# A change to a kernel

A Trainium2 kernel in raw Bass. Each change is traced through the code before it is run; then its result is given, and at the end why.

## The inputs

From the reference program:

~~~python
kernel_name = 'mk_flamingo_gated_d2_seqx_r8_e08ac3'
~~~

The reference program's inputs, by name, type and shape:

~~~text
x: float32 [16, 64, 256]
ctx_2048: float32 [16, 64, 256]
mask_Bx1xSxS_fk0: float32 [16, 1, 64, 64]
g_xattn: float32 [2]
g_ffn: float32 [2]
L0_xattn_Wq: float32 [256, 256]
L0_xattn_Wk: float32 [256, 256]
L0_xattn_Wv: float32 [256, 256]
L0_xattn_Wo: float32 [256, 256]
L0_xattn_gate: float32 [1, 32, 1, 1]
L0_ffn_wg: float32 [256, 8]
L0_ffn_W: float32 [8, 256, 256]
L0_ffn_b: float32 [8, 256]
L1_xattn_w: float32 [256]
L1_xattn_u: float32 [256]
L1_ffn_w_gate: float32 [8, 256]
L1_ffn_w1: float32 [8, 704, 256]
L1_ffn_w2: float32 [8, 256, 704]
L1_ffn_w3: float32 [8, 704, 256]
~~~

## The kernel

This version passes the check below. Parts that the changes do not touch are left out, as marked.

~~~python
import math
from contextlib import ExitStack
import concourse.bass as bass
from concourse import mybir
F32 = mybir.dt.float32
F32R = mybir.dt.float32r
I32 = mybir.dt.int32
BF16 = mybir.dt.bfloat16
ALU = mybir.AluOpType
ACT = mybir.ActivationFunctionType
AX = mybir.AxisListType
B, S, HID, H = 16, 64, 256, 32
D = HID // H
P = 128
BT = 2
NT = B // BT
T1 = NT - 2
KT = HID // P
# ... lines 19 to 22 left out
NE = 8
# ... lines 24 to 28 left out
C_ID = 0
C_COSQ, C_SINQ, C_COSK, C_SINK = 128, 136, 144, 152
C_HM = 160
C_EV = 168
C_ONE = 176
C_TRI = C_ONE + 128
C_POS = C_TRI + 128
# ... lines 36 to 44 left out
C_TT1 = C_SEG1 + T1 * 8
C_FULL = C_TT1 + 2 * T1
# ... lines 47 to 55 stand in the diff
Q_IN, LUT_MIN, Q_OUT = 128.0, -128.0, 65536.0
def build(nc, A, out, H4):
# ... lines 58 to 60 left out
    out_rows = out[0:B * S, :].rearrange("(t p) h -> p t h", p=P)
    H4_rows = H4.rearrange("(t p) h -> p t h", p=P)
    w_rows = A["w"].rearrange("e p n -> p e n")
    ctx = ExitStack()
    with ctx:
# ... lines 66 to 72 stand in the diff
            return front.enter_context(nc.sbuf_tensor(name, shape, dt))
        def mid(name, shape, dt=F32):
            return middle.enter_context(nc.sbuf_tensor(name, shape, dt))
        def at(name, shape, dt=F32):
            return attn.enter_context(nc.sbuf_tensor(name, shape, dt, side="right"))
        def late(name, shape, dt=F32):
            return ctx.enter_context(nc.sbuf_tensor(name, shape, dt, side="right"))
        def sem(name):
            return ctx.enter_context(nc.semaphore(name))
        def bank(name):
            return ctx.enter_context(nc.psum_tensor(name, [P, 512], F32))
        LG = keep("LG", [P, NT, NE])
        CN = keep("CN", [P, C_N])
# ... lines 86 to 92 stand in the diff
        onesb = keep("onesb", [P, P], BF16)
        idb = keep("idb", [P, P], BF16)
# ... lines 95 to 97 left out
        ident = CN[:, C_ID:C_ID + P]
# ... lines 99 to 171 left out
        front.close()
        middle.close()
# ... lines 174 to 180 stand in the diff
        sc = keep("sc", [P, NT, NE])
        key = keep("key", [P, NT, NE])
# ... lines 183 to 191 left out
        ex = keep("ex", [P, 4, NE])
# ... lines 193 to 211 left out
        gi = keep("gi", [P, N2], I32)
        so = keep("so", [P, N2])
        si = keep("si", [P, N2], I32)
        ejc = keep("ejc", [1, N2, NE])
        ejs = keep("ejs", [1, N2])
# ... lines 217 to 223 stand in the diff
        pos1 = keep("pos1", [P, TOPK * T1], BF16)
        valw1 = keep("valw1", [P, TOPK * T1, 3, N1], BF16)
        table1 = keep("table1", [P, 2, N1])
        tw1 = keep("tw1", [P, N1])
# ... lines 228 to 238 stand in the diff
        ld_const, ld_x0, ld_x, ld_gate, ld_proj, ld_attn, ld_ffn = (sem(n) for n in ("ld_const", "ld_x0", "ld_x", "ld_gate", "ld_proj", "ld_attn", "ld_ffn"))
        zeroed, mrow_zero, half_in, prep, prep_act = sem("zeroed"), sem("mrow_zero"), sem("half_in"), sem("prep"), sem("prep_act")
        ln_sync = [sem(f"ln{i}_sync") for i in range(4)]
        gate_step = sem("gate_step")
        held = sem("held")
        ln_eps = [sem(f"ln{i}_eps") for i in range(4)]
        ln_stat = [sem(f"ln{i}_stat") for i in range(4)]
        ln_rstd = [sem(f"ln{i}_rstd") for i in range(4)]
        ln_done = [sem(f"ln{i}_done") for i in range(4)]
        hnT, hc_self, hc_ctx = sem("hnT"), sem("hc_self"), sem("hc_ctx")
        q_in, k_in = sem("q_in"), sem("k_in")
        q_mm, kv_mm, q_rot, k_rot, v_in = sem("q_mm"), sem("kv_mm"), sem("q_rot"), sem("k_rot"), sem("v_in")
        qT, kT, q_hi, k_hi, q_lo, k_lo = sem("qT"), sem("kT"), sem("q_hi"), sem("k_hi"), sem("q_lo"), sem("k_lo")
        qx, mk_in = sem("qx"), sem("mk_in")
        s_mm, s_max, mT, m_hi, m_lo, m_row = sem("s_mm"), sem("s_max"), sem("mT"), sem("m_hi"), sem("m_lo"), sem("m_row")
        t_mm, p_exp, pv_mm, o_in, ao_in = sem("t_mm"), sem("p_exp"), sem("pv_mm"), sem("o_in"), sem("ao_in")
        aoT_mm, aoT_in, wo_mm, x1_in = sem("aoT_mm"), sem("aoT_in"), sem("wo_mm"), sem("x1_in")
        h2T_mm, h2T_in, lg_mm, l_max, l_exp, comb_in = (sem(n) for n in ("h2T_mm", "h2T_in", "lg_mm", "l_max", "l_exp", "comb_in"))
        combT_mm, combT_in, e_mm, e_add = sem("combT_mm"), sem("combT_in"), sem("e_mm"), sem("e_add")
        h3T_mm, kk_in, arg_in, dec_exp, ev_in = sem("h3T_mm"), sem("kk_in"), sem("arg_in"), sem("dec_exp"), sem("ev_in")
# ... lines 259 to 265 stand in the diff
        route_step, rk_mm, tb_mm, route, e_of = sem("route_step"), sem("rk_mm"), sem("tb_mm"), sem("route"), sem("e_of")
        nd_mul, nd_sum = sem("nd_mul"), sem("nd_sum")
        w0_hi, w0_lo, h2_hi, h2_lo = sem("w0_hi"), sem("w0_lo"), sem("h2_hi"), sem("h2_lo")
        used_in, val_in, oh_in = sem("used_in"), sem("val_in"), sem("oh_in")
        routeb, valw_in, tw_mm, wts_in = sem("routeb"), sem("valw_in"), sem("tw_mm"), sem("wts_in")
        idx_cp, xT_mm, xT_in, up_mm, silu, h_in = (sem(n) for n in ("idx_cp", "xT_mm", "xT_in", "up_mm", "silu", "h_in"))
        gathered = [sem(f"gathered{i}") for i in range(2)]
        hT_mm, hT_in_a, hT_in_v, y_mm, y_sc, added, idx_cp2 = (sem(n) for n in ("hT_mm", "hT_in_a", "hT_in_v", "y_mm", "y_sc", "added", "idx_cp2"))
        block = ctx.enter_context(nc.Block())
        def after(eng, s, t, per, n):
            if isinstance(t, int):
                if t * per + n > 0:
                    eng.wait_ge(s, t * per + n)
            else:
                eng.wait_ge(s, t * per + n)
# ... lines 281 to 314 left out
        def _(sp):
# ... lines 316 to 324 left out
            sp.dma_start(wc[:, :], A["wdec"]).then_inc(ld_ffn, 16)
            sp.dma_start(uc[:, :], A["u"]).then_inc(ld_ffn, 16)
            sp.dma_start(b0[:, :], A["b"]).then_inc(ld_ffn, 16)
            sp.dma_start(wg0[:, :, :], A["wg"].rearrange("(c p) n -> p c n", p=P)).then_inc(ld_ffn, 16)
            sp.dma_start(wg1[:, :, :], A["wgateT"].rearrange("(c p) n -> p c n", p=P)).then_inc(ld_ffn, 16)
            for c, e, n, raw in w0_raw:
                sp.dma_start(raw, A["WT"][e:e + n, c * P:(c + 1) * P, :].rearrange("e p n -> p e n")).then_inc(ld_ffn, 16)
            sp.wait_ge(mrow_zero, 1)
            def shift_rows(t):
                after(sp, m_lo, t, 1, 1)
                after(sp, t_mm, t - 1, 8, 8)
                for b in range(BT):
                    for hl in range(2):
                        for s in range(2):
                            r = 2 * hl + s
# ... lines 340 to 346 stand in the diff
                after(sp, ln_done[3], u, 1, 1)
                sp.dma_start(H4_rows[:, u, :], h4[par][:, :]).then_inc(h4_out, 16)
            def tile(t, par, prev2, prev, nxt):
                shift_rows(t)
# ... lines 351 to 393 stand in the diff
        def _(pool):
            pool.memset(mhalf[:, :], -0.5).then_inc(half_in, 1)
# ... lines 396 to 402 left out
            def ctx_of(t):
                after(pool, kv_mm, t - 1, BT, BT)
                for c in range(KT):
                    pool.tensor_copy(HC[:, c, :, S:P], CT[:, c, bass.ts(t, P)].rearrange("p (b k) -> p b k", b=BT)).then_inc(hc_ctx, 1)
# ... lines 407 to 447 left out
            def gather(j, par):
                after(pool, xT_mm, j - 2, 1, 1)
                if isinstance(j, int) and j < N1:
                    pool.sem_inc(held, 1)
                    pool.indirect_dma_start(xg[par][:, :], None, H4[0:T1 * P, :], bass.IndirectOffsetOnAxis(ap=gi1[:, j:j + 1], axis=0)).then_inc(gathered[par], 16)
                elif isinstance(j, int) and j == N1:
                    pool.sem_inc(held, 1)
                    pool.indirect_dma_start(xg[par][:, :], None, H4, bass.IndirectOffsetOnAxis(ap=gi[:, 0:1], axis=0)).then_inc(gathered[par], 16)
                else:
                    pool.tensor_copy(idx_in[par][:, :], gi[:, bass.ts(j - N1, 1)]).then_inc(idx_cp, 1)
# ... lines 458 to 464 stand in the diff
                else:
                    pool.tensor_copy(idx_out[:, :], si[:, bass.ts(j - N1, 1)]).then_inc(idx_cp2, 1)
                    after(pool, idx_cp2, j - N1, 1, 1)
# ... lines 468 to 474 stand in the diff
            gather(0, 0)
            gather(1, 1)
# ... lines 477 to 479 left out
            gather(2, 0)
            wkv_sums(pool, NT - 2)
# ... lines 482 to 512 stand in the diff
                return act.activation(dst, src, ACT.Copy, scale=scale)
            act.dma_start(gts[:, 0:4], A["gates"].partition_broadcast(P)).then_inc(ld_gate, 16)
# ... lines 515 to 518 left out
            def evac_hn(t):
                after(act, hnT, t, 1, 1)
                after(act, kv_mm, t - 1, BT, BT)
                copy(HC[:, :, :, 0:S], ba[:, 0:KT * P].rearrange("p (c b s) -> p c b s", c=KT, b=BT)).then_inc(hc_self, 1)
            def evac_q(t):
                after(act, q_mm, t, 1, 1)
                after(act, q_rot, t - 1, 1, 1)
                copy(qw[:, :], bb[:, 0:HID]).then_inc(q_in, 1)
# ... lines 527 to 540 left out
            def spread(t, par):
                after(act, q_lo, t, 1, 1)
                after(act, t_mm, t - 2, 8, 8)
                for h in range(HG):
                    act.activation(Qx[par][:, :, :, h, :], qs[:, :, :, :].bitcast(F32), ACT.Copy,
                                   scale=CN[:, C_HM + h:C_HM + h + 1]).then_inc(qx, 1)
# ... lines 547 to 592 left out
            def decay(u):
                after(act, arg_in, u, 1, 1)
                act.activation(EX[:, :, :, :], AR[:, 0, :, :, :], ACT.Exp).then_inc(dec_exp, 1)
                for i in range(2):
                    act.activation(VE[:, i, 1, :, :].rearrange("p (c b) s -> p c (b s)", c=KT), AR[:, 1, i, :, :], ACT.Exp,
                                   scale=-1.0).then_inc(dec_exp, 1)
            def evac_h4(u, o=bs[1]):
                after(act, h4T_mm, u, 1, 1)
                copy(h4T[:, :, :], o[:, 0:KT * P].rearrange("p (c n) -> p c n", c=KT)).then_inc(h4T_in, 1)
            def store_x(u):
                act.wait_ge(x3_in, u + 1)
                act.dma_start(out_rows[:, u, :], X[:, u, :]).then_inc(x_late, 16)
            def store_h4(u):
                act.wait_ge(ln_done[3], u + 1)
                act.dma_start(H4_rows[:, u, :], h4[u % 2][:, :]).then_inc(h4_late, 16)
            def router(u, o=bs[1]):
                after(act, rl_mm, u, 1, 1)
                copy(LG[:, u, :], o[:, HID:HID + NE]).then_inc(rl_in, 1)
# ... lines 611 to 620 left out
            def tile(t, par, prev2, prev, nxt):
# ... lines 622 to 657 left out
                attend(t, 3)
# ... lines 659 to 748 stand in the diff
            dve.memset(Op[:, :, 0:1], NEG_INF).then_inc(zeroed, 1)
            dve.memset(PQ[:, :, :, 0:1], 0.0).then_inc(zeroed, 1)
            def ln_stats(n, t):
                dve.sem_inc(held, 1)
                dve.bn_stats(st[:, n, :], X[:, t, :]).then_inc(ln_sync[n], 1)
# ... lines 754 to 756 left out
            def ln_apply(n, t, par=0):
                if n < 3:
                    after(dve, (hnT, h2T_mm, h3T_mm)[n], t - 1, 1, 1)
                after(dve, ln_rstd[n], t, 1, 1)
                after(dve, ln_stat[n], t, 1, 1)
                dve.tensor_scalar((hn, h2, h3, h4[par])[n][:, :], X[:, t, :], mv[:, n, 0:1], rstd[:, n, 1:2],
                                  ALU.subtract, ALU.mult).then_inc(ln_done[n], 1)
# ... lines 764 to 889 left out
            def wkv_inverse(u):
                link = Chain(dve, inverse, u, 1)
                after(dve, nd_sum, u, 2, 2)
                link(dve.reciprocal(ND[:, 1, :, :], ND[:, 1, :, :]))
                link.end()
            def wkv_out(u):
                dve.tensor_tensor(yy[:, :, :], flat(ND[:, 0, :, :]), flat(ND[:, 1, :, :]), ALU.mult).then_inc(y_in, 1)
            def residual3(u, o=bs[1]):
                after(dve, yT_mm, u, 1, 1)
                dve.scalar_tensor_tensor(X[:, u, :], o[:, 0:HID], tg[:, 2:3], X[:, u, :], ALU.mult, ALU.add).then_inc(x3_in, 1)
                after(dve, x3_in, u, 1, 1)
            n_r = [0]
            def step(ins):
                n_r[0] += 1
                ins.then_inc(route_step, 1)
                dve.wait_ge(route_step, n_r[0])
            def cols(ap, n, k):
                return ap.rearrange("p (n o) -> p n o", o=1).to_broadcast([P, n, k])
            def rows(ap, n, k):
# ... lines 909 to 955 left out
            def early_rows():
                dve.tensor_scalar(val1[:, :, 0, :], val1[:, :, 2, :], CN[:, C_TOK:C_TOK + 1], None, ALU.mult).then_inc(val1_in, 1)
                dve.tensor_tensor(val1[:, :, 1, :], val1[:, :, 2, :], cols(ttb1[:, :], TOPK * T1, N1), ALU.mult).then_inc(val1_in, 1)
                for q in range(3):
                    h = slice(4 * q, 4 * q + 4)
                    dve.tensor_tensor(ohp[:, h, :], rows(posb[:, :], 4, P), cols(pos1[:, h], 4, P), ALU.is_equal).then_inc(oh1_in, 1)
# ... lines 962 to 999 left out
            def early_weights_in():
# ... lines 1001 to 1004 left out
                dve.tensor_tensor(tb1[:, :], tw1[:, :], w3[:, 2, :], ALU.add).then_inc(wts1_in, 1)
            def ranks():
                dve.wait_ge(rk_mm, 1)
                count = bt[0][:, 0:NE]
                within = bt[0][:, P:P + NE * NT].rearrange("p (e t) -> p e t", e=NE)
# ... lines 1010 to 1016 stand in the diff
                step(ins)
                step(dve.tensor_reduce(slot[:, :], tmp[:, :, :, :].rearrange("p k t e -> p (k t) e"), AX.X, ALU.add))
                step(dve.tensor_scalar(jb[:, :], slot[:, :], (P - 1) / 2, 1.0 / P, ALU.subtract, ALU.mult))
                step(dve.tensor_scalar(jt[:, :], jb[:, :], ROUND, ROUND, ALU.add, ALU.subtract))
                dve.scalar_tensor_tensor(pos[:, :], jt[:, :], -float(P), slot[:, :], ALU.mult, ALU.add)
                step(dve.tensor_tensor(val[:, :, 2, :], rows(CN[:, C_POS:C_POS + N2], TOPK * NT, N2), cols(jt[:, :], TOPK * NT, N2), ALU.is_equal))
                dve.tensor_scalar(val[:, :, 0, :], val[:, :, 2, :], CN[:, C_TOK:C_TOK + 1], None, ALU.mult).then_inc(val_in, 1)
                dve.tensor_tensor(val[:, :, 1, :], val[:, :, 2, :], cols(ttb[:, :], TOPK * NT, N2), ALU.mult).then_inc(val_in, 1)
            def rows_of():
                for q in range(4):
                    h = slice(4 * q, 4 * q + 4)
                    dve.tensor_tensor(ohp[:, h, :], rows(posb[:, :], 4, P), cols(pos[:, h], 4, P), ALU.is_equal).then_inc(oh_in, 1)
            def tables():
                dve.wait_ge(tb_mm, 1)
                step(dve.tensor_copy(table[:, :, :], bt[1][:, 0:3 * N2].rearrange("p (k j) -> p k j", k=3)))
                dve.scalar_tensor_tensor(gi[:, :], table[:, 1, :], float(P), table[:, 0, :], ALU.mult, ALU.add).then_inc(route, 1)
                step(dve.scalar_tensor_tensor(tok[:, :], table[:, 1, :], float(P), table[:, 0, :], ALU.mult, ALU.add))
# ... lines 1034 to 1043 stand in the diff
                                      cols(wp[:, k, :, :].rearrange("p c t -> p (c t)"), TOPK * NT, N2), ALU.mult).then_inc(valw_in, 1)
            def late_weights_in():
                dve.wait_ge(tw_mm, 1)
                w3 = bt[0][:, 0:3 * N2].rearrange("p (k j) -> p k j", k=3)
                step(dve.tensor_copy(tw[:, :], w3[:, 0, :]))
                step(dve.tensor_tensor(tw[:, :], tw[:, :], w3[:, 1, :], ALU.add))
                dve.tensor_tensor(tb[:, :], tw[:, :], w3[:, 2, :], ALU.add).then_inc(wts_in, 1)
            def h_turned(j):
# ... lines 1052 to 1062 stand in the diff
            dve.wait_ge(zeroed, 6)
            for i in range(2):
# ... lines 1065 to 1067 left out
            dve.tensor_tensor(Idup[:, 0:S], CN[:, C_ID:C_ID + S], CN[:, C_ID + S:C_ID + P], ALU.add).then_inc(prep, 1)
            dve.tensor_tensor(Idup[:, S:P], CN[:, C_ID:C_ID + S], CN[:, C_ID + S:C_ID + P], ALU.add).then_inc(prep, 1)
            dve.tensor_copy(Lm[:, :], CN[:, C_ONE:C_ONE + P]).then_inc(prep, 1)
            dve.tensor_copy(posb[:, :], CN[:, C_POS:C_POS + P]).then_inc(routeb, 1)
            dve.tensor_copy(trib[:, :], CN[:, C_TRI:C_TRI + P]).then_inc(routeb, 1)
            dve.tensor_copy(ttb[:, :], CN[:, C_TT:C_TT + TOPK * NT]).then_inc(routeb, 1)
            dve.tensor_copy(ttb1[:, :], CN[:, C_TT1:C_TT1 + TOPK * T1]).then_inc(routeb, 1)
            dve.tensor_copy(idb[:, :], ident).then_inc(routeb, 1)
# ... lines 1076 to 1162 left out
            dve.memset(hh[:, I:IT * P], 0.0).then_inc(zr, 1)
            dve.wait_ge(zr, 2)
# ... lines 1165 to 1168 left out
            ln_apply(1, u)
            looked_up(0, T1)
# ... lines 1171 to 1176 stand in the diff
            mix(u, 1)
            split(0, T1)
# ... lines 1179 to 1183 left out
            early_weights_in()
            h_turned(0)
# ... lines 1186 to 1234 stand in the diff
            pe.wait_ge(ld_const, 16)
            def transposed(dst, src, done):
                for c in range(KT):
                    ins = pe.transpose(dst[:, c * P:(c + 1) * P], src[:, c * P:(c + 1) * P], ident)
# ... lines 1239 to 1390 left out
            def turn_h4(u, par, o=bs[1]):
                after(pe, ln_done[3], u, 1, 1)
                transposed(o, h4[par], h4T_mm)
            def router_logits(u, o=bs[1]):
                after(pe, h4T_in, u, 1, 1)
                for c in range(KT):
                    ins = pe.matmul(o[:, HID:HID + NE], h4T[:, c, :], wg1[:, c, :], start=(c == 0), stop=(c == KT - 1))
                ins.then_inc(rl_mm, 1)
# ... lines 1399 to 1438 left out
            def late_weights():
                pe.wait_ge(valw_in, 3)
                for i in range(TOPK * NT):
# ... lines 1442 to 1472 stand in the diff
                    o = bb if i < 4 else bc
                    ins = pe.transpose(o[:, (i % 4) * P:(i % 4 + 1) * P], hh[:, i * P:(i + 1) * P], ident)
# ... lines 1475 to 1497 stand in the diff
            for b in range(BT):
# ... lines 1499 to 1569 left out
            turn_heads(u, False, bt[1])
            output(u)
            after(pe, o_in, u, G, G)
# ... lines 1573 to 1582 stand in the diff
                experts0(u, n)
            after(pe, xT_in, 1, 1, 1)
            bias0(u)
            pe.wait_ge(route1, 1)
            turn_h(0)
# ... lines 1588 to 1640 stand in the diff
def constants():
    import numpy as np
    c = np.zeros((P, C_N), np.float32)
    c[:, C_ID:C_ID + P] = np.eye(P)
# ... lines 1645 to 1649 left out
    scale = np.float32(1 / math.sqrt(D))
# ... lines 1651 to 1675 left out
def kernel(x, ctx_2048, mask_Bx1xSxS_fk0, g_xattn, g_ffn, L0_xattn_Wq, L0_xattn_Wk, L0_xattn_Wv, L0_xattn_Wo,
# ... lines 1677 to 1683 left out
    arrays = {
        "x": f(x), "ctxT": f(np.asarray(ctx_2048).reshape(B * S, HID).T), "mask": f(mask_Bx1xSxS_fk0), "const": constants(),
        "Wq": f(L0_xattn_Wq), "Wkv": f(np.concatenate([L0_xattn_Wk, L0_xattn_Wv], 1)), "Wo": f(L0_xattn_Wo),
        "gates": f(np.stack([gx[0], gf[0], gx[1], gf[1]])), "head_gate": f(np.asarray(L0_xattn_gate).reshape(-1)),
# ... lines 1688 to 1695 stand in the diff
    nc = bacc.Bacc("TRN2", target_bir_lowering=False, num_devices=1)
    A = {n: nc.dram_tensor(f"in_{n}", a.shape, mybir.dt.from_np(a.dtype), kind="ExternalInput").ap() for n, a in arrays.items()}
    out = nc.dram_tensor("out_x", (B * S + P, HID), F32, kind="ExternalOutput").ap()
    H4 = nc.dram_tensor("normed", (B * S, HID), F32, kind="Internal").ap()
# ... lines 1700 to 1702 left out
~~~

## The check

Each version is built for the chip and then run in the instruction-level simulator with its race detector on. The run must end, and the outputs must be finite and agree with the reference within bounds. A version can fail by a data race, a semaphore race, a deadlock, NaN or inf, wrong values, a read of memory that it has not written, or a refusal by the build. The simulator fills memory that was never written with NaN and refuses most reads of bytes that still belong to an earlier tile.

## Change 1, to the kernel above

~~~diff
--- before.py
+++ after.py
@@ -47,9 +47,11 @@
 C_N = C_FULL + 8
 TOPK = 2
 I = 704
-IH = I // 2
+CHUNKS = ((0, 256), (256, 256), (512, I - 512))
+NC = len(CHUNKS)
+W13 = KT * 2 * I
 IT = -(-I // P)
-WE = KT * 4 * IH + IT * HID
+WE = W13 + IT * HID
 N1 = -(-(T1 * P * TOPK - NE * (P - 1)) // P)
 N2 = (B * S * TOPK - N1 * P + NE * (P - 1)) // P
 NJ = N1 + N2
@@ -66,7 +68,6 @@
         front = ExitStack()
         middle = ExitStack()
         attn = ExitStack()
-        early = ExitStack()
         def keep(name, shape, dt=F32):
             return ctx.enter_context(nc.sbuf_tensor(name, shape, dt))
         def sb(name, shape, dt=F32):
@@ -86,7 +87,7 @@
         tg = keep("tg", [P, 4])
         idx_in = [keep(f"idx_in{i}", [P, 1], I32) for i in range(2)]
         idx_out = keep("idx_out", [P, 1], I32)
-        ys = keep("ys", [P, HID])
+        ys = [keep(f"ys{i}", [P, HID]) for i in range(2)]
         X = keep("X", [P, NT, HID])
         posb = keep("posb", [P, P], BF16)
         trib = keep("trib", [P, P], BF16)
@@ -174,7 +175,9 @@
         attn.close()
         xg = [keep(f"xg{i}", [P, HID]) for i in range(2)]
         xgT = keep("xgT", [P, KT, P])
-        sg = keep("sg", [P, 2, IH])
+        xh = keep("xh", [P, KT, P], F32R)
+        xl = keep("xl", [P, KT, P], F32R)
+        sg = keep("sg", [P, I])
         hh = keep("hh", [P, IT * P])
         hT = keep("hT", [P, IT, P])
         li = keep("li", [P, NT, NE], I32)
@@ -217,7 +220,6 @@
         ej = keep("ej", [1, N2], I32)
         tb1 = keep("tb1", [P, N1])
         gi1 = keep("gi1", [P, N1], I32)
-        e2 = [keep(f"e2{i}", [P, IT, HID]) for i in range(2)]
         used1 = keep("used1", [P, NE, T1], BF16)
         upto1 = keep("upto1", [P, NE, T1], BF16)
         stay1 = keep("stay1", [P, NE, T1])
@@ -228,11 +230,11 @@
         ejc1 = ejc[:, 0:N1, :]
         ejs1 = keep("ejs1", [1, N1])
         ej1 = keep("ej1", [1, N1], I32)
-        e13 = [keep("e130", [P, KT, 4, IH]), early.enter_context(nc.sbuf_tensor("e131", [P, KT, 4, IH], F32))]
-        early.close()
-        wr_all = late("wr_all", [P, NE, WE])
-        w13 = wr_all[:, :, 0:KT * 4 * IH].rearrange("p e (c q n) -> p e c q n", c=KT, q=4)
-        w2 = wr_all[:, :, KT * 4 * IH:WE].rearrange("p e (i n) -> p e i n", i=IT)
+        w13 = [keep(f"up{i}", [P, KT, 2 * I]) for i in range(2)]
+        wh, wl = [None, None], [None, None]
+        for i in (1, 0):
+            wh[i], wl[i] = keep(f"wh{i}", [P, KT, 2 * I], F32R), keep(f"wl{i}", [P, KT, 2 * I], F32R)
+        w2 = late("w2", [P, NE, IT, HID])
         bs = [bank(f"bank_s{i}") for i in range(2)]
         bt = [bank(f"bank_t{i}") for i in range(2)]
         bo, ba, bb, bc = bank("bank_o"), bank("bank_a"), bank("bank_b"), bank("bank_c")
@@ -259,7 +261,8 @@
         y_in, yT_mm, x3_in = sem("y_in"), sem("yT_mm"), sem("x3_in")
         h4T_mm, h4T_in, rl_mm, rl_in, x_out = sem("h4T_mm"), sem("h4T_in"), sem("rl_mm"), sem("rl_in"), sem("x_out")
         rope_step, heads_step, mix_step, wkv_step, inverse, mk_hi = (sem(n) for n in ("rope_step", "heads_step", "mix_step", "wkv_step", "inverse", "mk_hi"))
-        ld_w, ld_e13, ld_e2 = sem("ld_w"), [sem(f"ld_e13{i}") for i in range(2)], [sem(f"ld_e2{i}") for i in range(2)]
+        ld_w2, ld_w13 = sem("ld_w2"), [sem(f"ld_w13{i}") for i in range(2)]
+        w_hi, w_lo, x_hi, x_lo = sem("w_hi"), sem("w_lo"), sem("x_hi"), sem("x_lo")
         h4_out, h4_late, x_late, z_out, zr = sem("h4_out"), sem("h4_late"), sem("x_late"), sem("z_out"), sem("zr")
         used1_in, rk1_mm, val1_in, oh1_in, tb1_mm, route1, e1_of = (sem(n) for n in ("used1_in", "rk1_mm", "val1_in", "oh1_in", "tb1_mm", "route1", "e1_of"))
         valw1_in, tw1_mm, wts1_in = sem("valw1_in"), sem("tw1_mm"), sem("wts1_in")
@@ -340,7 +343,7 @@
                             sp.dma_start(mrow[r:r + 1, b, :].rearrange("o (g x) -> o g x", x=P).bitcast(F32),
                                          mhl[32 * b + 16 * s:32 * b + 16 * s + 16, hl, :].bitcast(F32)).then_inc(m_row, 16)
             sp.wait_ge(zr, 1)
-            sp.dma_start(out[B * S:B * S + P, :], ys[:, :]).then_inc(z_out, 16)
+            sp.dma_start(out[B * S:B * S + P, :], ys[0][:, :]).then_inc(z_out, 16)
             def store(u, par):
                 after(sp, x3_in, u, 1, 1)
                 sp.dma_start(out_rows[:, u, :], X[:, u, :]).then_inc(x_out, 16)
@@ -351,43 +354,33 @@
                 if prev2:
                     store(t - 2, par)
             over_tiles(sp, tile)
+            def stream(j, par, e):
+                sp.dma_start(w13[par][:, :, :].rearrange("p c n -> p (c n)"),
+                             w_rows[:, bass.ts(e, 1), 0:W13].rearrange("p o n -> p (o n)")).then_inc(ld_w13[par], 16)
             def early13(j):
                 if j == 0:
                     sp.wait_ge(e1_of, 1)
                 e = sp.value_load(ej1[0:1, j:j + 1], min_val=0, max_val=NE - 1)
-                after(sp, up_mm, j - 2, 4, 4)
-                sp.dma_start(e13[j % 2][:, :, :, :].rearrange("p c q n -> p (c q n)"),
-                             w_rows[:, bass.ts(e, 1), 0:KT * 4 * IH].rearrange("p o n -> p (o n)")).then_inc(ld_e13[j % 2], 16)
-            def early2(j):
-                e = sp.value_load(ej1[0:1, j:j + 1], min_val=0, max_val=NE - 1)
-                after(sp, y_mm, j - 2, 1, 1)
-                sp.dma_start(e2[j % 2][:, :, :].rearrange("p i n -> p (i n)"),
-                             w_rows[:, bass.ts(e, 1), KT * 4 * IH:WE].rearrange("p o n -> p (o n)")).then_inc(ld_e2[j % 2], 16)
-            def resident(e):
-                sp.dma_start(wr_all[:, e, :], w_rows[:, e, :]).then_inc(ld_w, 16)
+                after(sp, up_mm, j - 2, NC, NC)
+                stream(j, j % 2, e)
+            def late13(j, par):
+                e = sp.value_load(ej[0:1, bass.ts(j - N1, 1)], min_val=0, max_val=NE - 1)
+                after(sp, w_lo, j - 2 - N1, NC, NC)
+                stream(j, par, e)
             early13(0)
-            early2(0)
             early13(1)
-            early2(1)
             sp.wait_ge(pv_mm, NT * G)
-            resident(7)
-            resident(6)
-            resident(5)
-            early13(2)
-            early2(2)
-            sp.wait_ge(e_add, NT)
-            resident(4)
-            early13(3)
-            early2(3)
-            resident(3)
-            resident(2)
-            early13(4)
-            early2(4)
-            sp.wait_ge(yT_mm, NT)
-            resident(1)
-            sp.wait_ge(rl_in, NT)
-            sp.wait_ge(up_mm, 4 * 4)
-            resident(0)
+            for e in range(0, NE, 2):
+                sp.dma_start(w2[:, e:e + 2, :, :].rearrange("p e i n -> p e (i n)"), w_rows[:, e:e + 2, W13:WE]).then_inc(ld_w2, 16)
+            for j in range(2, N1):
+                early13(j)
+            sp.wait_ge(e_of, 1)
+            for j in (N1, N1 + 1):
+                sp.wait_ge(up_mm, NC * (j - 1))
+                late13(j, j % 2)
+            with sp.Fori(N1 + 2, NJ - 1, 2) as j:
+                late13(j, 1)
+                late13(j + 1, 0)
             sp.wait_ge(z_out, 16)
             sp.wait_ge(added, 16 * NJ)
         @block.gpsimd
@@ -458,7 +451,7 @@
                     after(pool, idx_cp, j - N1 - 1, 1, 1)
                     pool.sem_inc(held, 1)
                     pool.indirect_dma_start(xg[par][:, :], None, H4, bass.IndirectOffsetOnAxis(ap=idx_in[par][:, :], axis=0)).then_inc(gathered[par], 16)
-            def add(j):
+            def add(j, par):
                 after(pool, added, j - 1, 16, 16)
                 if isinstance(j, int) and j < N1:
                     rows, at_rows = out[0:T1 * P, :], gi1[:, j:j + 1]
@@ -468,7 +461,7 @@
                     rows, at_rows = out, idx_out[:, :]
                 after(pool, y_sc, j, 1, 1)
                 pool.sem_inc(held, 1)
-                pool.indirect_dma_start(rows, bass.IndirectOffsetOnAxis(ap=at_rows, axis=0), ys[:, :], None,
+                pool.indirect_dma_start(rows, bass.IndirectOffsetOnAxis(ap=at_rows, axis=0), ys[par][:, :], None,
                                         compute_op=ALU.add).then_inc(added, 16)
             pool.wait_ge(h4_out, 16 * T1)
             pool.wait_ge(route1, 1)
@@ -482,31 +475,30 @@
             gather(3, 1)
             rstd_of(2, NT - 1)
             pool.wait_ge(x_out, 16 * T1)
-            add(0)
+            add(0, 0)
             gather(4, 0)
             rstd_of(3, NT - 2)
             rstd_of(3, NT - 1)
-            add(1)
+            add(1, 1)
             pool.wait_ge(h4_late, 16 * (NT - T1))
             pool.wait_ge(route, 1)
             gather(5, 1)
-            add(2)
+            add(2, 0)
             pool.wait_ge(route, 2)
             gather(6, 0)
-            add(3)
+            add(3, 1)
             pool.wait_ge(x_late, 16 * (NT - T1))
             pool.wait_ge(z_out, 16)
             def slots(j, par):
                 gather(j + 2, par)
-                add(j - 1)
+                add(j - 1, 1 - par)
             slots(5, 1)
             with pool.Fori(6, NJ - 3, 2) as j:
                 slots(j, 0)
                 slots(j + 1, 1)
             slots(NJ - 3, 0)
-            add(NJ - 3)
-            add(NJ - 2)
-            add(NJ - 1)
+            for j in range(NJ - 3, NJ):
+                add(j, j % 2)
         @block.scalar
         def _(act):
             def copy(dst, src, scale=1.0):
@@ -659,90 +651,115 @@
                 heads_out(t, 2)
                 heads_out(t, 3)
             over_tiles(act, tile)
-            def rows_in(j, o=ba, at=0):
+            def rows_in(j):
                 after(act, xT_mm, j, 1, 1)
-                after(act, up_mm, j - 1, 4, 4)
-                copy(xgT[:, :, :], o[:, at:at + KT * P].rearrange("p (c n) -> p c n", c=KT)).then_inc(xT_in, 1)
+                after(act, up_mm, j - 1, NC, NC)
+                copy(xgT[:, :, :], bo[:, HID:HID + KT * P].rearrange("p (c n) -> p c n", c=KT)).then_inc(xT_in, 1)
+            def rows_high(j):
+                after(act, xT_mm, j, 1, 1)
+                after(act, up_mm, j - 1, NC, NC)
+                copy(xh[:, :, :], bt[1][:, 0:KT * P].rearrange("p (c n) -> p c n", c=KT)).then_inc(x_hi, 1)
+            def high_w(j, par, n):
+                if n == 0:
+                    after(act, ld_w13[par], j, 8, 16 - 8 * par)
+                    after(act, up_mm, j - 2, NC, NC)
+                at, k = 2 * CHUNKS[n][0], 2 * CHUNKS[n][1]
+                copy(wh[par][:, :, at:at + k], w13[par][:, :, at:at + k]).then_inc(w_hi, 1)
             def h_turned(j):
                 after(act, hT_mm, j, 2, 1)
                 after(act, y_mm, j - 1, 1, 1)
                 copy(hT[:, 0:4, :], bb[:, :].rearrange("p (i n) -> p i n", i=4)).then_inc(hT_in_a, 1)
-            def gates(j, i):
-                after(act, up_mm, j, 4, 2 * i + 1)
-                after(act, h_in, j - 1, 2, i + 1)
-                act.activation(sg[:, i, :], bs[0][:, 0:IH], ACT.Silu).then_inc(silu, 1)
-            def scaled(j):
+            def gates(j, n):
+                after(act, up_mm, j, NC, n + 1)
+                after(act, h_in, j - 1, NC, n + 1)
+                at, k = CHUNKS[n]
+                act.activation(sg[:, at:at + k], (bs[0], bs[1], ba)[n][:, 0:k], ACT.Silu).then_inc(silu, 1)
+            def scaled(j, par):
                 after(act, y_mm, j, 1, 1)
-                after(act, added, j - 1, 16, 16)
+                after(act, added, j - 2, 16, 16)
                 if isinstance(j, int) and j < N1:
                     if j == 0:
                         act.wait_ge(wts1_in, 1)
                     weight = tb1[:, j:j + 1]
                 else:
                     weight = tb[:, bass.ts(j - N1, 1)]
-                act.activation(ys[:, :], bo[:, 0:HID], ACT.Copy, scale=weight).then_inc(y_sc, 1)
+                act.activation(ys[par][:, :], bo[:, 0:HID], ACT.Copy, scale=weight).then_inc(y_sc, 1)
             u = NT - 1
             evac_ao(u, bt[1])
             decay(u - 1)
-            rows_in(0, bo, HID)
+            rows_in(0)
             gates(0, 0)
             evac_h2(u)
             high_h2(u)
             gate(u)
             gates(0, 1)
-            rows_in(1, bo, HID)
+            gates(0, 2)
+            rows_in(1)
             evac_comb(u)
             h_turned(0)
             gates(1, 0)
             evac_kk(u, bt[0])
-            scaled(0)
+            gates(1, 1)
+            gates(1, 2)
             decay(u)
-            gates(1, 1)
-            rows_in(2, bo, HID)
+            scaled(0, 0)
+            rows_in(2)
             h_turned(1)
             gates(2, 0)
+            gates(2, 1)
+            store_x(u)
+            scaled(1, 1)
+            gates(2, 2)
+            store_h4(u)
             store_x(u - 1)
-            scaled(1)
-            store_x(u)
-            gates(2, 1)
             store_h4(u - 1)
+            evac_h4(u, bt[0])
+            router(u, bt[0])
             evac_h4(u - 1, bt[1])
             router(u - 1, bt[1])
-            store_h4(u)
-            evac_h4(u, bt[0])
-            router(u, bt[0])
             h_turned(2)
-            rows_in(3, bo, HID)
+            rows_in(3)
             gates(3, 0)
             gates(3, 1)
-            scaled(2)
+            gates(3, 2)
+            scaled(2, 0)
             h_turned(3)
-            rows_in(4, bo, HID)
+            rows_in(4)
             gates(4, 0)
+            high_w(N1, N1 % 2, 0)
             gates(4, 1)
-            scaled(3)
-            rows_in(5)
-            def slots(j):
+            high_w(N1, N1 % 2, 1)
+            gates(4, 2)
+            high_w(N1, N1 % 2, 2)
+            scaled(3, 1)
+            rows_high(N1)
+            def slots(j, par):
                 h_turned(j - 1)
+                high_w(j + 1, 1 - par, 0)
                 gates(j, 0)
+                high_w(j + 1, 1 - par, 1)
                 gates(j, 1)
-                rows_in(j + 1)
+                gates(j, 2)
+                rows_high(j + 1)
+                high_w(j + 1, 1 - par, 2)
                 if isinstance(j, int) and j == N1 + 1:
                     act.wait_ge(wts_in, 1)
-                scaled(j - 1)
-            slots(N1)
-            slots(N1 + 1)
-            with act.Fori(N1 + 2, NJ - 1) as j:
-                slots(j)
+                scaled(j - 1, 1 - par)
+            slots(N1, 1)
+            slots(N1 + 1, 0)
+            slots(N1 + 2, 1)
+            with act.Fori(N1 + 3, NJ - 1, 2) as j:
+                slots(j, 0)
+                slots(j + 1, 1)
             h_turned(NJ - 2)
-            gates(NJ - 1, 0)
-            gates(NJ - 1, 1)
-            scaled(NJ - 2)
+            for n in range(NC):
+                gates(NJ - 1, n)
+            scaled(NJ - 2, (NJ - 2) % 2)
             h_turned(NJ - 1)
-            scaled(NJ - 1)
+            scaled(NJ - 1, (NJ - 1) % 2)
         @block.vector
         def _(dve):
-            dve.memset(ys[:, :], 0.0).then_inc(zr, 1)
+            dve.memset(ys[0][:, :], 0.0).then_inc(zr, 1)
             for i in range(2):
                 dve.memset(Vx[i][:, :, :, :, :], 0.0).then_inc(zeroed, 1)
                 dve.memset(mk2[i][:, :, :].bitcast(F32), 0.0).then_inc(zeroed, 1)
@@ -1010,7 +1027,11 @@
                 step(dve.tensor_tensor(gtj[:, :, :], cols(count, NE, NT), rows(CN[:, C_J128:C_J128 + NT], NE, NT), ALU.is_gt))
                 step(dve.tensor_reduce(ex[:, 0, :], gtj[:, :, :], AX.X, ALU.add))
                 step(dve.tensor_tensor_scan(ex[:, 1, :], onesb[:, 0:NE], ex[:, 0, :], 0.0, ALU.mult, ALU.add))
+                dve.tensor_tensor(ejc[:, :, :], CN[0:1, C_POS:C_POS + N2].rearrange("p (n o) -> p n o", o=1).to_broadcast([1, N2, NE]),
+                                  ex[0:1, 1, :].rearrange("p (o k) -> p o k", o=1).to_broadcast([1, N2, NE]), ALU.is_ge)
                 step(dve.tensor_tensor(ex[:, 2, :], ex[:, 1, :], ex[:, 0, :], ALU.subtract))
+                step(dve.tensor_reduce(ejs[:, :], ejc[:, :, :], AX.X, ALU.add))
+                dve.tensor_scalar(ej[:, :], ejs[:, :], float(NE - 1), None, ALU.min).then_inc(e_of, 1)
                 step(dve.scalar_tensor_tensor(rank[:, :, :], cols(ex[:, 2, :], NE, NT), float(P), within, ALU.mult, ALU.add))
                 for k in range(TOPK):
                     ins = dve.tensor_tensor(tmp[:, k, :, :], oh[:, k, :, :], rank[:, :, :].rearrange("p e t -> p t e"), ALU.mult)
@@ -1034,10 +1055,6 @@
                 step(dve.tensor_scalar(so[:, :], table[:, 2, :], -1.0, 1.0, ALU.mult, ALU.add))
                 step(dve.scalar_tensor_tensor(so[:, :], so[:, :], CN[:, C_OWN:C_OWN + 1], tok[:, :], ALU.mult, ALU.add))
                 dve.tensor_copy(si[:, :], so[:, :]).then_inc(route, 1)
-                step(dve.tensor_tensor(ejc[:, :, :], CN[0:1, C_POS:C_POS + N2].rearrange("p (n o) -> p n o", o=1).to_broadcast([1, N2, NE]),
-                                       ex[0:1, 1, :].rearrange("p (o k) -> p o k", o=1).to_broadcast([1, N2, NE]), ALU.is_ge))
-                step(dve.tensor_reduce(ejs[:, :], ejc[:, :, :], AX.X, ALU.add))
-                dve.tensor_scalar(ej[:, :], ejs[:, :], float(NE - 1), None, ALU.min).then_inc(e_of, 1)
             def late_weights():
                 for k in range(3):
                     dve.tensor_tensor(valw[:, :, k, :], val[:, :, 2, :],
@@ -1052,11 +1069,24 @@
                 after(dve, hT_mm, j, 2, 2)
                 after(dve, y_mm, j - 1, 1, 1)
                 dve.tensor_copy(hT[:, 4:IT, :], bc[:, 0:(IT - 4) * P].rearrange("p (i n) -> p i n", i=IT - 4)).then_inc(hT_in_v, 1)
-            def gates(j, i):
-                after(dve, silu, j, 2, i + 1)
-                after(dve, up_mm, j, 4, 2 * i + 2)
-                after(dve, hT_mm, j - 1, 2, 2)
-                dve.tensor_tensor(hh[:, i * IH:(i + 1) * IH], sg[:, i, :], bs[1][:, 0:IH], ALU.mult).then_inc(h_in, 1)
+            def gates(j, n):
+                after(dve, silu, j, NC, n + 1)
+                if n == 0:
+                    after(dve, hT_mm, j - 1, 2, 2)
+                at, k = CHUNKS[n]
+                dve.tensor_tensor(hh[:, at:at + k], sg[:, at:at + k], (bs[0], bs[1], ba)[n][:, k:2 * k], ALU.mult).then_inc(h_in, 1)
+            def low_w(j, par, n):
+                after(dve, w_hi, j - N1, NC, n + 1)
+                if n == 0:
+                    after(dve, up_mm, j - 2, NC, NC)
+                at, k = 2 * CHUNKS[n][0], 2 * CHUNKS[n][1]
+                dve.tensor_tensor(wl[par][:, :, at:at + k], w13[par][:, :, at:at + k], wh[par][:, :, at:at + k].bitcast(F32),
+                                  ALU.subtract).then_inc(w_lo, 1)
+            def rows_low(j):
+                after(dve, x_hi, j - N1, 1, 1)
+                after(dve, up_mm, j - 1, NC, NC)
+                dve.tensor_tensor(xl[:, :, :], bt[1][:, 0:KT * P].rearrange("p (c n) -> p c n", c=KT), xh[:, :, :].bitcast(F32),
+                                  ALU.subtract).then_inc(x_lo, 1)
             dve.wait_ge(ld_x0, 16)
             ln_stats(0, 0)
             ln_apply(0, 0)
@@ -1171,6 +1201,7 @@
             gates(0, 0)
             gate(u)
             gates(0, 1)
+            gates(0, 2)
             wkv_scans(w)
             mix(u, 0)
             weigh(0, T1)
@@ -1186,49 +1217,66 @@
             ln_apply(2, u)
             gates(1, 0)
             wkv_args(u)
+            gates(1, 1)
+            gates(1, 2)
             wkv_inverse(w)
             wkv_out(w)
             wkv_products(dve, u)
-            gates(1, 1)
             wkv_scans(u)
             h_turned(1)
             wkv_sums(dve, u)
+            gates(2, 0)
+            wkv_inverse(u)
+            wkv_out(u)
             residual3(w, bt[1])
             ln_stats(3, w)
-            wkv_inverse(u)
-            wkv_out(u)
-            gates(2, 0)
+            gates(2, 1)
+            residual3(u, bt[0])
             ln_apply(3, w, w % 2)
-            residual3(u, bt[0])
             ln_stats(3, u)
+            gates(2, 2)
+            ln_apply(3, u, u % 2)
             stay()
-            ln_apply(3, u, u % 2)
-            gates(2, 1)
             select(T1, NT)
             h_turned(2)
             ranks()
             gates(3, 0)
             rows_of()
             gates(3, 1)
+            gates(3, 2)
             h_turned(3)
             tables()
             gates(4, 0)
+            low_w(N1, N1 % 2, 0)
             gates(4, 1)
+            low_w(N1, N1 % 2, 1)
+            gates(4, 2)
+            low_w(N1, N1 % 2, 2)
+            rows_low(N1)
+            h_turned(4)
             shares(T1, NT)
             looked_up(T1, NT)
             weigh(T1, NT)
             split(T1, NT)
             late_weights()
-            h_turned(4)
-            gates(N1, 0)
-            gates(N1, 1)
+            def slots(j, par):
+                if not (isinstance(j, int) and j == N1):
+                    h_turned(j - 1)
+                gates(j, 0)
+                low_w(j + 1, 1 - par, 0)
+                gates(j, 1)
+                low_w(j + 1, 1 - par, 1)
+                gates(j, 2)
+                rows_low(j + 1)
+                low_w(j + 1, 1 - par, 2)
+            slots(N1, 1)
             late_weights_in()
-            def slots(j):
-                h_turned(j - 1)
-                gates(j, 0)
-                gates(j, 1)
-            with dve.Fori(N1 + 1, NJ) as j:
-                slots(j)
+            with dve.Fori(N1 + 1, NJ - 1, 2) as j:
+                slots(j, 0)
+                slots(j + 1, 1)
+            h_turned(NJ - 2)
+            for n in range(NC):
+                gates(NJ - 1, n)
             h_turned(NJ - 1)
         @block.tensor
         def _(pe):
@@ -1442,31 +1490,50 @@
                     ins = pe.matmul(bt[0][:, 0:3 * N2], ohp[:, i, :], valw[:, i, :, :].rearrange("p k j -> p (k j)"),
                                     start=(i == 0), stop=(i == TOPK * NT - 1))
                 ins.then_inc(tw_mm, 1)
-            def turn_rows(j, par, o=ba, at=0):
+            def turn_rows(j, par):
                 after(pe, gathered[par], j, 8, 16 - 8 * par)
+                if not (isinstance(j, int) and j == N1):
+                    after(pe, x_lo, j - 1 - N1, 1, 1)
+                for c in range(KT):
+                    ins = pe.transpose(bt[1][:, c * P:(c + 1) * P], xg[par][:, c * P:(c + 1) * P], ident)
+                ins.then_inc(xT_mm, 1)
+            def early_rows(j):
+                after(pe, gathered[j % 2], j, 8, 16 - 8 * (j % 2))
                 after(pe, xT_in, j - 1, 1, 1)
+                after(pe, y_sc, j - 2, 1, 1)
                 for c in range(KT):
-                    ins = pe.transpose(o[:, at + c * P:at + (c + 1) * P], xg[par][:, c * P:(c + 1) * P], ident)
+                    ins = pe.transpose(bo[:, HID + c * P:HID + (c + 1) * P], xg[j % 2][:, c * P:(c + 1) * P], ident)
                 ins.then_inc(xT_mm, 1)
             def expert(j):
                 return pe.value_load(ej[0:1, bass.ts(j - N1, 1)], min_val=0, max_val=NE - 1)
-            def up_half(j, i, w):
-                for k, free in enumerate((silu, h_in)):
-                    after(pe, free, j, 2, i)
-                    for c in range(KT):
-                        ins = pe.matmul(bs[k][:, 0:IH], xgT[:, c, :], w(c, 2 * i + k), start=(c == 0), stop=(c == KT - 1))
+            def early_expert(j):
+                return pe.value_load(ej1[0:1, j:j + 1], min_val=0, max_val=NE - 1)
+            def early_up(j, n):
+                if n == 0:
+                    after(pe, xT_in, j, 1, 1)
+                    after(pe, ld_w13[j % 2], j, 8, 16 - 8 * (j % 2))
+                after(pe, h_in, j - 1, NC, n + 1)
+                at, k = CHUNKS[n]
+                for c in range(KT):
+                    ins = pe.matmul((bs[0], bs[1], ba)[n][:, 0:2 * k], xgT[:, c, :], w13[j % 2][:, c, 2 * at:2 * (at + k)],
+                                    start=(c == 0), stop=(c == KT - 1))
+                ins.then_inc(up_mm, 1)
+            def up(j, par):
+                after(pe, x_hi, j - N1, 1, 1)
+                for n, (at, k) in enumerate(CHUNKS):
+                    after(pe, h_in, j - 1, NC, n + 1)
+                    after(pe, w_hi, j - N1, NC, n + 1)
+                    o, cols = (bs[0], bs[1], ba)[n][:, 0:2 * k], slice(2 * at, 2 * (at + k))
+                    for i, (x, w) in enumerate(((xh, wh[par]), (xh, wl[par]), (xl, wh[par]))):
+                        if i == 1:
+                            after(pe, w_lo, j - N1, NC, n + 1)
+                        if n == 0 and i == 2:
+                            after(pe, x_lo, j - N1, 1, 1)
+                        for c in range(KT):
+                            ins = pe.matmul(o, x[:, c, :], w[:, c, cols], start=(i == 0 and c == 0), stop=(i == 2 and c == KT - 1))
                     ins.then_inc(up_mm, 1)
-            def early_up(j, i):
-                if i == 0:
-                    after(pe, xT_in, j, 1, 1)
-                    pe.wait_ge(ld_e13[j % 2], 16 * (j // 2 + 1))
-                up_half(j, i, lambda c, q: e13[j % 2][:, c, q, :])
-            def up(j, e):
-                after(pe, xT_in, j, 1, 1)
-                for i in range(2):
-                    up_half(j, i, lambda c, q: w13[:, bass.ts(e, 1), c, q, :].rearrange("p o n -> p (o n)"))
             def turn_h(j):
-                after(pe, h_in, j, 2, 2)
+                after(pe, h_in, j, NC, NC)
                 after(pe, hT_in_a, j - 1, 1, 1)
                 after(pe, hT_in_v, j - 1, 1, 1)
                 for i in range(IT):
@@ -1475,23 +1542,18 @@
                     if i == 3:
                         ins.then_inc(hT_mm, 1)
                 ins.then_inc(hT_mm, 1)
-            def down_of(j, w):
+            def down(j, e):
                 after(pe, hT_in_a, j, 1, 1)
                 after(pe, hT_in_v, j, 1, 1)
                 after(pe, y_sc, j - 1, 1, 1)
                 for i in range(IT):
                     k = P if i < IT - 1 else I - (IT - 1) * P
-                    ins = pe.matmul(bo[:, 0:HID], hT[0:k, i, :], w(k, i), start=(i == 0), stop=(i == IT - 1))
+                    ins = pe.matmul(bo[:, 0:HID], hT[0:k, i, :], w2[0:k, bass.ts(e, 1), i, :].rearrange("p o n -> p (o n)"),
+                                    start=(i == 0), stop=(i == IT - 1))
                 ins.then_inc(y_mm, 1)
-            def early_down(j):
+            def early_down(j, e):
                 after(pe, xT_in, j + 1, 1, 1)
-                pe.wait_ge(ld_e2[j % 2], 16 * (j // 2 + 1))
-                down_of(j, lambda k, i: e2[j % 2][0:k, i, :])
-            def down(j, e):
-                down_of(j, lambda k, i: w2[0:k, bass.ts(e, 1), i, :].rearrange("p o n -> p (o n)"))
-            def early_rows(j):
-                after(pe, y_sc, j - 2, 1, 1)
-                turn_rows(j, j % 2, bo, HID)
+                down(j, e)
             turn_hn(0)
             pe.wait_ge(ld_proj, 16 * 3)
             project_q(0)
@@ -1573,10 +1635,12 @@
             early_rows(0)
             after(pe, rl_in, u - 2, 1, 1)
             after(pe, kk_in, u - 1, 1, 1)
+            after(pe, x1_in, u, 1, 1)
             early_up(0, 0)
             turn_h2(u)
             gate_logits(u)
             early_up(0, 1)
+            early_up(0, 2)
             early_rows(1)
             turn_comb(u)
             for n in range(E0 // 2):
@@ -1588,53 +1652,62 @@
             early_weights()
             early_up(1, 0)
             turn_h3(u, False, bt[0])
-            early_down(0)
             early_up(1, 1)
+            pe.wait_ge(wts1_in, 1)
+            early_up(1, 2)
+            pe.wait_ge(e1_of, 1)
+            pe.wait_ge(ld_w2, 16 * (NE // 2))
+            e = early_expert(0)
+            early_down(0, e)
             turn_y(u - 1, bt[1])
             early_rows(2)
             turn_h(1)
             early_up(2, 0)
-            early_down(1)
+            early_up(2, 1)
+            e = early_expert(1)
+            early_down(1, e)
             turn_y(u, bt[0])
-            early_up(2, 1)
+            early_up(2, 2)
+            turn_h4(u, u % 2, bt[0])
+            router_logits(u, bt[0])
             turn_h4(u - 1, (u - 1) % 2, bt[1])
             router_logits(u - 1, bt[1])
-            turn_h4(u, u % 2, bt[0])
-            router_logits(u, bt[0])
             turn_h(2)
             early_rows(3)
             early_up(3, 0)
             late_ranks()
             early_up(3, 1)
-            early_down(2)
+            early_up(3, 2)
+            e = early_expert(2)
+            early_down(2, e)
             late_table()
             turn_h(3)
             early_rows(4)
-            early_up(4, 0)
-            early_up(4, 1)
-            early_down(3)
+            for n in range(NC):
+                early_up(4, n)
+            e = early_expert(3)
+            early_down(3, e)
             turn_rows(N1, N1 % 2)
             turn_h(4)
-            pe.wait_ge(e_of, 1)
-            pe.wait_ge(ld_w, 16 * NE)
-            e = expert(N1)
-            up(N1, e)
+            up(N1, N1 % 2)
             late_weights()
             turn_rows(N1 + 1, (N1 + 1) % 2)
-            early_down(4)
+            e = early_expert(4)
+            down(4, e)
             pe.wait_ge(wts_in, 1)
+            pe.wait_ge(e_of, 1)
             def slots(j, par):
-                e_last, e = expert(j - 1), expert(j)
+                e = expert(j - 1)
                 turn_h(j - 1)
-                up(j, e)
+                up(j, par)
                 turn_rows(j + 1, 1 - par)
-                down(j - 1, e_last)
+                down(j - 1, e)
             with pe.Fori(N1 + 1, NJ - 1, 2) as j:
                 slots(j, 0)
                 slots(j + 1, 1)
             e_last, e = expert(NJ - 2), expert(NJ - 1)
             turn_h(NJ - 2)
-            up(NJ - 1, e)
+            up(NJ - 1, (NJ - 1) % 2)
             down(NJ - 2, e_last)
             turn_h(NJ - 1)
             down(NJ - 1, e)
@@ -1688,8 +1761,8 @@
         "wg": f(L0_ffn_wg), "WT": f(np.asarray(L0_ffn_W).transpose(0, 2, 1)), "b": f(L0_ffn_b),
         "wdec": f(np.asarray(L1_xattn_w).reshape(KT, P).T), "u": f(np.asarray(L1_xattn_u).reshape(KT, P).T), "wgateT": f(np.asarray(L1_ffn_w_gate).T),
         "w": f(np.concatenate([
-            np.stack([np.asarray(w).transpose(0, 2, 1).reshape(NE, HID, 2, IH) for w in (L1_ffn_w1, L1_ffn_w3)], 3)
-            .reshape(NE, KT, P, 4 * IH).transpose(0, 2, 1, 3).reshape(NE, P, KT * 4 * IH),
+            np.concatenate([np.asarray(w).transpose(0, 2, 1)[:, :, at:at + k] for at, k in CHUNKS for w in (L1_ffn_w1, L1_ffn_w3)], 2)
+            .reshape(NE, KT, P, 2 * I).transpose(0, 2, 1, 3).reshape(NE, P, W13),
             np.pad(np.asarray(L1_ffn_w2).transpose(0, 2, 1), ((0, 0), (0, IT * P - I), (0, 0)))
             .reshape(NE, IT, P, HID).transpose(0, 2, 1, 3).reshape(NE, P, IT * HID)], 2)),
     }
~~~

### Trace

1. Hunks in order.
- Constants: `IH` gives way to `CHUNKS`, `NC`=3, `W13`; `WE`.
- Buffers: `early` removed; `ys` becomes two; `xh`, `xl` (F32R) new; `sg` reshaped; `e2`, `e13`, `wr_all` become `w13[2]`, `wh[2]`, `wl[2]`, `w2`.
- Semaphores: `ld_w2`, `ld_w13`, `w_hi`, `w_lo`, `x_hi`, `x_lo`.
- SP: `stream`, `early13`, `late13`, four `w2` loads.
- Pool: `add(j, par)`.
- ACT: `rows_in`, `rows_high`, `high_w`, `gates`, `scaled`; the tail is reordered, h4 work included.
- DVE: `ej` moves into `ranks`; `low_w`, `rows_low`, `gates`; tail reordered.
- PE: `turn_rows` into `bt[1]`, `early_up`, `up`, `down`; tail reordered, `turn_h4` and `router_logits` included.
- Host: the weight layout.

2. Numbers. NT=8, T1=6, KT=2. N1=ceil(520/128)=5, N2=2424//128=18, NJ=23. W13=2·2·704=2816 and WE=2816+1536=4352, as before. Host layout per chunk is w1 then w3, at columns 2·at to 2·(at+k). `early_up` reads 2*at..2*(at+k), and `gates` takes 0:k for silu and k:2k for the product. Chunk outputs are 512, 512 and 384 fp32 columns, each within one bank. Layout agrees.

3. Space. Old weights beyond the temporary `e131`: 12288+11264+139264 = 162816 bytes. New: 22528+45056+49152 = 116736, plus 2048 for `xh`/`xl` and 1024 for `ys1`. That phase shrinks. The attention-phase total gains only 1024 bytes and cannot be formed, because its lines are left out.

4. Does `w2` land on attention data still in use? `w2` takes the top 49152 bytes on the right. Old `resident(7)`, `(6)`, `(5)` covered the top 52224 bytes behind the same `sp.wait_ge(pv_mm, NT * G)`. The new range is inside that one. What `used1` and its neighbours now overlay at their shifted addresses rests on left-out lines.

5. `ld_w13`. Early j=0 waits 16, j=1 waits 8+8=16, j=2 waits 32, j=4 waits 48. `early13(2)` waits `up_mm`≥3, so slot 0 is free. Late j=5 waits `up_mm`≥12 and j=6 waits 15. The Fori runs 7, 9, ..., 21. j=7 waits `w_lo`≥3, meaning `low_w(5)` has read slot 1, and j+1 reaches 22. One load per slot is in flight at a time.

6. `ys` rotation. `scaled(j, par)` waits `added`≥16(j-1), so add j-2 is complete before its buffer is rewritten. `add(j)` waits `y_sc`≥j+1. Middle trip j=8: 112 means adds 0 to 6 landed, and `ys[0]` was last read by add 6. Agrees.

7. Bank `bo`. Rows use columns 256:512 and down uses 0:256. `early_rows(2)` waits `y_sc`≥1, after down 0. `early_down(0)` waits `xT_in`≥2, so ACT has finished rows 1. For j=3, rows wait `y_sc`≥2. ACT reads and PE writes alternate.

8. Bank `bt[1]`. `turn_rows(5)` has no `x_lo` wait, yet DVE's `tables` reads `bt[1]`. PE waits `gathered[1]`≥48, the gather waits `route`≥1, and that increment follows the stepped table copy. Ordered.

9. `yy`. Does `wkv_out(u)` overwrite it before `turn_y(u - 1)` has read it, now that `residual3(w)` comes later? DVE passes `h_turned(1)` first, which waits for `turn_h(1)`, issued by PE after `turn_y(u - 1)`. The Trainium skill's TensorE page states that matmuls complete in program order, so the read is finished.

10. `ej`. `ejc` is written without a step, then the stepped subtract follows, then the reduce. The printed wait on the later DVE instruction puts a completed one between them. `e_of` then comes once, before SP's and PE's late reads.

11. h4 order. PE now issues `turn_h4(u, u % 2, bt[0])`, `router_logits(u, bt[0])`, `turn_h4(u - 1, ...)`, `router_logits(u - 1, ...)`. ACT likewise has `evac_h4(u, bt[0])`, `router(u, bt[0])`, then the u-1 pair. Do the counts still fit? The waits are cumulative: `after(act, h4T_mm, u, 1, 1)` means `h4T_mm`≥8 with u=7, and `after(pe, h4T_in, u, 1, 1)` means `h4T_in`≥8.

12. How many increments exist on arrival? The printed tails hold the turns of tiles 6 and 7 only. The two late tiles match `h4_late` at 16·(NT-T1), and the removed `sp.wait_ge(rl_in, NT)` shows eight router results in all. So six precede, from loop code that is left out. The last line of `transposed` is also left out, but the wait form `t*1+1` implies one increment per tile.

13. Run it.
- PE: `turn_h4(7)` waits `ln_done[3]`≥8, then brings `h4T_mm` from 6 to 7. `router_logits(7)` waits `h4T_in`≥8, which stands at 6.
- ACT: `evac_h4(7)` waits `h4T_mm`≥8, which stands at 7.
- The eighth increment belongs to `turn_h4(6)`, behind PE's blocked wait.

Neither engine moves. Even if ACT's wait passed, one evacuation would give only 7, and ACT's next evacuation sits behind `router(7)`, which needs the blocked matmul.

14. Is that point reached? DVE needs both `ln_apply(3, ...)`. They follow `gates(2, 2)`, whose silu ACT issues after `store_x(u)` and `scaled(1, 1)`. `store_x(u)` needs `residual3(u)`, before `gates(2, 2)` on DVE, fed by `turn_y(u)`. `scaled(1)` needs down 1, which needs `xT_in`≥3, already issued on ACT. Pool's `rstd_of(3, ...)` needs `xT_mm`≥3 and `y_sc`≥1, both earlier. No earlier block appears; the engines get there.

15. Remaining places. `hT` chunks: `turn_h` waits `h_in`≥3j+3. `up(5)` waits `x_hi`, `w_hi`, `w_lo`, `x_lo` at base j-N1, all starting from zero. ACT writes `xh` and `wh`, and DVE writes `xl` and `wl`, before PE reads them. `up(5)` and these writes come after the stall in any case.

16. Weighing. The swapped h4 order against tile-numbered cumulative waits stalls PE and ACT on every schedule. Aliasing over left-out attention buffers is only possible and cannot be shown. The forecast is a deadlock between `router_logits(u)` and `evac_h4(u)`.

Verdict before the run: it deadlocks (chance of passing: 3 in 100).

### Result

The version deadlocked.

~~~text
DeadlockException: Deadlock detected!
simulate(): machine quiescent with 41 timeline(s) still parked — deadlock:
  core 0 I-1568: parked on SemWait { wait: SyncWait { sync_type: semaphore, id: 185, ant_name: Some("h4T_mm"), wait_mode: sem_ge_imm, wait_value: Some(8), wait_reg: None }, receive_overhead_ns: 8 }
  core 0 I-270: parked on SemWait { wait: SyncWait { sync_type: semaphore, id: 222, ant_name: Some("e_of"), wait_mode: sem_ge_imm, wait_value: Some(1), wait_reg: None }, receive_overhead_ns: 0 }
  core 0 I-3415: parked on SemWait { wait: SyncWait { sync_type: semaphore, id: 188, ant_name: Some("rl_in"), wait_mode: sem_ge_imm, wait_value: Some(8), wait_reg: None }, receive_overhead_ns: 7 }
[cut]
~~~

## Trying a fix

Step 13 found it: ACT's `h4T_mm` wait for 8 is `evac_h4(u, bt[0])`. The `rl_in` wait for 8 and SP's `e_of` wait follow from it; the message is cut. Both engines need tile `u - 1` first, and swapping one alone would still stall.

~~~diff
--- before.py
+++ after.py
@@ -714,8 +714,8 @@
             store_x(u - 1)
             store_h4(u - 1)
+            evac_h4(u - 1, bt[1])
+            router(u - 1, bt[1])
             evac_h4(u, bt[0])
             router(u, bt[0])
-            evac_h4(u - 1, bt[1])
-            router(u - 1, bt[1])
             h_turned(2)
             rows_in(3)
@@ -1669,8 +1669,8 @@
             turn_y(u, bt[0])
             early_up(2, 2)
+            turn_h4(u - 1, (u - 1) % 2, bt[1])
+            router_logits(u - 1, bt[1])
             turn_h4(u, u % 2, bt[0])
             router_logits(u, bt[0])
-            turn_h4(u - 1, (u - 1) % 2, bt[1])
-            router_logits(u - 1, bt[1])
             turn_h(2)
             early_rows(3)
~~~

`h4T_mm`, `h4T_in`, `rl_mm` and `rl_in` now go 6, 7, 8 in the order of their waits, and `router(u - 1)` frees `h4T` before `evac_h4(u)` writes it. No count or space changes. The late stores may stay swapped, as DVE's increments that they wait for need no ACT call that stands behind them. The streamed slots after the stall have not run yet; their printed waits recount cleanly, but a race or overlay over left-out lines remains possible. Chance of passing: 85 in 100.

The patched version passed the check.

The run confirms that restoring tile `u - 1` first on PE and ACT ends the deadlock, and that the streamed slots behind it pass; the patched version was not run on a chip. The patch cures the fault and adds no wait. It gives up the h4 order with tile `u` first and keeps the rest of the change. The two hunks ran together, so the run does not show that both are needed; the printed waits do.

## Why change 1 failed

Semaphore counts come from issue order, while the wait values come from the tile number. The rule comes from the code: cumulative waits on queues that block in order. The kernel before the change had the same waits, and was protected by issuing tile u-1's turn, evacuation and router before tile u's on both engines. The same waits would hang a chip (not run).

The trace in hindsight. The forecast was right, and steps 11 to 13 decided it. One detail in step 14 is false: it says that both `ln_apply(3, ...)` calls follow `gates(2, 2)` on the vector engine, but `ln_apply(3, w, w % 2)` stands before it and only `ln_apply(3, u, u % 2)` follows. The step's conclusion does not depend on this. Step 12 rested on left-out lines for the six earlier turns and for one increment per tile; the first run's message fits both, and so does the pass. Step 14's claim that the engines arrive there is supported by the first run. The doubt in step 4 about attention buffers under shifted addresses named no second fault. The patched version keeps that layout, so the simulator met no fault from it.

To carry over. When a change reorders per-tile calls whose waits are computed as tile number plus one on a shared counting semaphore, recount the semaphore at each call on both engines: a later tile issued first can wait for an increment that sits behind it. Where every counted increment comes without the blocked calls, as for the late stores that the patched version leaves swapped, the reorder does not deadlock.
